# A change to a kernel

A Trainium2 kernel in raw Bass. Each change is traced through the code before it is run; then its result is given, and at the end why.

## The inputs

From the reference program:

~~~python
kernel_name = 'mk_macaron_d1_jaxref_r8_4f13b4'
~~~

The reference program's inputs, by name, type and shape:

~~~text
L0_attn_x: float32 [4, 1024, 128]
L0_attn_Wq: float32 [128, 128]
L0_attn_Wk: float32 [128, 128]
L0_attn_Wv: float32 [128, 128]
L0_attn_Wo: float32 [128, 128]
L0_attn_gamma: float32 [128]
L0_attn_beta: float32 [128]
L0_attn_Wg1: float32 [128, 8]
L0_attn_Wg2: float32 [8, 128]
L0_ffn_Wr: float32 [8, 128]
L0_ffn_br: float32 [8]
L0_ffn_W1: float32 [8, 512, 128]
L0_ffn_b1: float32 [8, 512]
L0_ffn_W2: float32 [8, 128, 512]
L0_ffn_b2: float32 [8, 128]
~~~

## The kernel

This version passes the check below. Parts that the changes do not touch are left out, as marked.

~~~python
from collections import namedtuple
from contextlib import ExitStack
import numpy as np
import concourse.bass as bass
from concourse import mybir
F32 = mybir.dt.float32
BF16 = mybir.dt.bfloat16
I32 = mybir.dt.int32
ALU = mybir.AluOpType
ACT = mybir.ActivationFunctionType
AX_X = mybir.AxisListType.X
P = 128
BATCH, SEQ, D = 4, 1024, 128
STEPS = SEQ // P
TOKEN_TILES = BATCH * STEPS
EXPERTS, FF = 8, 512
FB = FF // P
GROUPS = 2
GROUP_STEPS = STEPS // GROUPS
GROUP_TILES = TOKEN_TILES // GROUPS
SLOT_TILES = GROUP_TILES + EXPERTS - 1
LAYER_TILES = GROUPS * SLOT_TILES
# ... lines 23 to 36 left out
for _name, _width in (("ident", P), ("carry_mask", P), ("decay_q", P), ("decay_k", P), ("decay_c", 1),
                      ("upper", P), ("ones", P), ("not_first", EXPERTS * GROUP_TILES),
                      ("prefer", EXPERTS), ("slot_tile", SLOT_TILES), ("token", TOKEN_TILES)):
# ... lines 40 to 44 left out
SLOT_BUFS = 4
ROLL = 2 * SLOT_BUFS
BIAS_W = FF + D
def step(k, it=0):
    return Step(2 * it + k, it + k // 2, k % 2)
def slot(k, it=0):
    return Slot(ROLL * it + k, ROLL // SLOT_BUFS * it + k // SLOT_BUFS, k % SLOT_BUFS, k % 2)
def wait(eng, sem, value):
    if isinstance(value, int) and value <= 0:
        return
    eng.wait_ge(sem, value)
def rolled(eng, body, first, loop_from, loop_to, end, by=2, edge=lambda: None):
    rounds = (loop_to - loop_from) // by
    for k in range(first, loop_from):
        body(k)
    if rounds:
        with eng.Fori(0, rounds) as it:
            edge()
            for k in range(loop_from, loop_from + by):
                body(k, it)
        edge()
    for k in range(loop_from + rounds * by, end):
        body(k)
class Experts:
    def __init__(self, eng, owner, most):
        self.eng, self.owner, self.most, self.regs = eng, owner, most, {}
    def forget(self):
# ... lines 72 to 76 left out
class Chain:
    def __init__(self, eng, sem):
        self.eng, self.sem, self.k = eng, sem, 0
    def link(self, ins):
        self.k += 1
        ins.then_inc(self.sem, 1)
        self.eng.wait_ge(self.sem, self.k)
def build(nc, x, w1t, bias, w2t, wrt, br, wqkv, wg1t, wg2, wo, gamma, beta, decay, const, out):
    with ExitStack() as ctx:
# ... lines 86 to 89 left out
        def sem(name):
            return ctx.enter_context(nc.semaphore(name))
        def by_slot(name, width, dt):
            return [nc.dram_tensor(f"{name}{g}", (SLOT_TILES * P, width), dt, kind="Internal").ap() for g in range(GROUPS)]
# ... lines 94 to 116 left out
        gateT = [sb(f"gateT{i}", [P, BATCH * P]) for i in range(2)]
        outer_all = sb("outer_all", [P, 2 * BATCH * UW])
        outer = [outer_all[:, i * BATCH * UW:(i + 1) * BATCH * UW] for i in range(2)]
        zeros = outer_all[:, 0:SLOT_TILES * D]
        slot_y = outer_all[:, 0:LAYER_TILES * D]
# ... lines 122 to 136 left out
        onehot = sb("onehot", [P, GROUP_TILES * EXPERTS])
        onehot_bf = sb("onehot_bf", [P, GROUP_TILES * EXPERTS], BF16)
        total = sb("total", [P, GROUP_TILES * EXPERTS])
        upto = sb("upto", [P, GROUP_TILES * EXPERTS])
        place = sb("place", [P, GROUP_TILES * EXPERTS])
        pick = place
        best = sb("best", [P, GROUP_TILES])
# ... lines 144 to 146 left out
        ended = sb("ended", [1, SLOT_TILES * EXPERTS])
        slot_of_f = sb("slot_of_f", [P, GROUP_TILES])
        owner_f = sb("owner_f", [1, SLOT_TILES])
        owner = [sb(f"owner{l}", [1, LAYER_TILES], I32) for l in range(LAYERS)]
        owner_bias = [sb(f"owner_bias{l}", [1, LAYER_TILES], I32) for l in range(LAYERS)]
        slot_of = [sb(f"slot_of{u}", [P, GROUP_TILES], I32) for u in range(UNITS)]
        token = sb("token", [P, TOKEN_TILES], I32)
        token_of = sb("token_of", [P, LAYER_TILES], I32)
        AHEAD, OUTPUT, ROUTED = 0, BATCH, 2 * BATCH
        LN_W = max(3 * BATCH, GROUP_TILES)
# ... lines 157 to 160 left out
        bank = [pb(f"bank{i}") for i in range(8)]
        def cst(name, rows=P):
            a, w = CONST[name]
            return const_sb[0:rows, a:a + w]
        ident = cst("ident")
        per_batch = lambda ap, w=D: ap.rearrange("p (b d) -> p b d", b=BATCH)
        of_step = lambda t, s, w=BATCH * D: t[:, bass.ds(s.n * w, w)]
        x_loaded = [sem(f"x_loaded{c}") for c in range(STEPS)]
        const_loaded, decay_loaded = sem("const_loaded"), sem("decay_loaded")
        router_loaded, attn_w_loaded, expert_w_loaded = sem("router_loaded"), sem("attn_w_loaded"), sem("expert_w_loaded")
        zeroed, slots_cleared = sem("zeroed"), sem("slots_cleared")
        bf_ready, wg_ready, wg_copied = sem("bf_ready"), sem("wg_ready"), sem("wg_copied")
        token_ready, no_token, tokens_cleared = sem("token_ready"), sem("no_token"), sem("tokens_cleared")
        by_layer = lambda name: [sem(f"{name}{l}") for l in range(LAYERS)]
        by_unit = lambda name: [sem(f"{name}{u}") for u in range(UNITS)]
        rn_done, rnT_ready, rnT_copied, rows_kept = sem("rn_done"), sem("rnT_ready"), sem("rnT_copied"), sem("rows_kept")
        logits_ready, logits_added = sem("logits_ready"), sem("logits_added")
        logits_added0 = [sem(f"logits_added0_{g}") for g in range(GROUPS)]
        ln_chain0 = [sem(f"ln_chain0_{g}") for g in range(GROUPS)]
# ... lines 180 to 183 left out
        fetched = [sem(f"fetched{c}") for c in range(STEPS)]
        slot_loaded = [[sem(f"slot_loaded{l}_{b}") for b in range(SLOT_BUFS)] for l in range(LAYERS)]
        slotT_ready, slotT_copied, up_done, b1_added, hT_ready, hT_copied, down_done, b2_added = (
            by_layer("slotT_ready"), by_layer("slotT_copied"), by_layer("up_done"), by_layer("b1_added"),
            by_layer("hT_ready"), by_layer("hT_copied"), by_layer("down_done"), by_layer("b2_added"))
        y_stored = [sem(f"y_stored{g}") for g in range(GROUPS)]
        res_stored, y_scattered = sem("res_stored"), sem("y_scattered")
        ln_chain, ln_ready, xn_done, xnT_ready, xnT_copied = (
            sem("ln_chain"), sem("ln_ready"), sem("xn_done"), sem("xnT_ready"), sem("xnT_copied"))
        qkv_ready, qkv_done, gate_ready, gate_done = sem("qkv_ready"), sem("qkv_done"), sem("gate_ready"), sem("gate_done")
        outer_done, kd_done, qT_ready, qdT_done = sem("outer_done"), sem("kd_done"), sem("qT_ready"), sem("qdT_done")
        state_ready, qS_done, o_in_done = sem("state_ready"), sem("qS_done"), sem("o_in_done")
        inter_ready, o_done, delta_ready, delta_masked, carry_done = (
            sem("inter_ready"), sem("o_done"), sem("delta_ready"), sem("delta_masked"), sem("carry_done"))
        on_done, onT_ready, onT_copied, gated, wo_ready, res_done = (
# ... lines 199 to 216 stand in the diff
            at = b * 3 * D + half * w * HD
            k_ = qkv[n % 2][:, at + D:at + D + w * HD].unsqueeze(2).to_broadcast([P, w * HD, HD])
            v_ = (qkv[n % 2][:, at + 2 * D:at + 2 * D + w * HD].rearrange("p (h e) -> p h e", e=HD)
                  .unsqueeze(2).to_broadcast([P, w, HD, HD]))
            u_ = outer[n % 2][:, b * UW + half * w * UH:b * UW + (half + 1) * w * UH]
            return eng.tensor_tensor(u_.rearrange("p (h d e) -> p h d e", d=HD, e=HD),
# ... lines 223 to 225 left out
        def _(sp):
# ... lines 227 to 236 left out
            for g in range(GROUPS):
                sp.dma_start(slot_tokens[g].rearrange("(p t) o -> p (t o)", p=P),
                             token_of[:, 0:SLOT_TILES]).then_inc(tokens_cleared, 16)
            AHEAD_LOADS = 5
            def experts(l):
                def load(s, g):
                    wait(sp, slotT_ready[l], s.n - SLOT_BUFS + 1)
                    sp.dma_start(slot_x[s.buf], slots_in[g][bass.ds((s.n - g * SLOT_TILES) * P, P), :]).then_inc(slot_loaded[l][s.buf], 16)
                def store(t, g):
                    sp.wait_ge(b2_added[l], t + 1)
                    sp.dma_start(slots_out[g][bass.ds((t - g * SLOT_TILES) * P, P), :],
                                 slot_y[:, bass.ds(t * D, D)]).then_inc(y_stored[g], 16)
                def load_tokens(g):
                    u = GROUPS * l + g
                    sp.wait_ge(tokens_sorted[u], 16 * GROUP_TILES)
                    sp.dma_start(token_of[:, g * SLOT_TILES:(g + 1) * SLOT_TILES],
                                 slot_tokens[g].rearrange("(t p) o -> p (t o)", p=P),
                                 allow_slow_non_contiguous=True).then_inc(tokens_loaded[u], 16)
                def move(k, it=0):
# ... lines 256 to 259 left out
                    if k + AHEAD_LOADS < LAYER_TILES:
                        load(slot(k + AHEAD_LOADS, it), int(k + AHEAD_LOADS >= SLOT_TILES))
                    if l == 0:
                        if k >= 0:
                            store(slot(k, it).n, int(k >= SLOT_TILES))
                sp.wait_ge(rows_sorted[GROUPS * l], 16 * GROUP_TILES)
                rolled(sp, move, -AHEAD_LOADS, SLOT_BUFS if l == 0 else SLOT_TILES - AHEAD_LOADS, SLOT_TILES - AHEAD_LOADS,
                       SLOT_TILES - AHEAD_LOADS, by=ROLL)
                sp.wait_ge(rows_sorted[GROUPS * l + 1], 16 * GROUP_TILES)
                rolled(sp, move, SLOT_TILES - AHEAD_LOADS, SLOT_TILES, LAYER_TILES - AHEAD_LOADS, LAYER_TILES, by=ROLL)
                if l == 1:
                    load_tokens(1)
            experts(0)
# ... lines 273 to 278 left out
            experts(1)
            sp.wait_ge(res_stored, 16 * STEPS)
            sp.wait_ge(y_scattered, 16 * LAYER_TILES)
        @block.gpsimd
        def _(pool):
# ... lines 284 to 286 left out
            def sort_rows(u):
# ... lines 288 to 291 left out
                for t in range(GROUP_TILES):
                    at = (u % GROUPS * GROUP_TILES + t) * D
# ... lines 294 to 296 left out
            def sort_tokens(u):
                pool.wait_ge(token_ready, 1)
                pool.wait_ge(tokens_cleared, 16 * GROUPS)
                for t in range(GROUP_TILES):
                    at = u % GROUPS * GROUP_TILES + t
# ... lines 302 to 304 left out
            def fetch(g, first, end):
                pool.wait_ge(y_stored[g], 16 * SLOT_TILES)
                for t in range(first, end):
                    at = (g * GROUP_TILES + t) * D
# ... lines 309 to 312 left out
            def scatter(g, first, end):
                pool.wait_ge(res_stored, 16 * STEPS)
                pool.wait_ge(tokens_loaded[GROUPS + g], 16)
                for t in range(first, end):
                    pool.wait_ge(b2_added[1], t + 1)
# ... lines 318 to 321 left out
            def decay_keys(n):
                pool.wait_ge(qkv_done, BATCH * (n + 1))
                wait(pool, delta_ready, n - 1)
                pool.tensor_tensor(per_batch(kd[n % 2][:, :]),
                                   qkv[n % 2][:, :].rearrange("p (b w) -> p b w", b=BATCH)[:, :, D:2 * D],
                                   cst("decay_k").unsqueeze(1).to_broadcast([P, BATCH, D]), ALU.mult).then_inc(kd_done, 1)
            def update_carry(n):
                pool.wait_ge(carry_done, n + 1)
                pool.tensor_tensor(carry_aged[:, :], carry[:, :], cst("decay_c").to_broadcast([P, BATCH * D]),
                                   ALU.mult).then_inc(carry_aged_done, 1)
                pool.wait_ge(carry_aged_done, n + 1)
                pool.wait_ge(delta_masked, n + 1)
# ... lines 334 to 345 left out
            fetch(0, 0, GROUP_TILES)
            share = GROUP_TILES // 4
            for n in range(STEPS):
                if n == 0:
                    pool.wait_ge(y_stored[1], 16 * SLOT_TILES)
# ... lines 351 to 362 left out
            scatter(0, EARLY_SCATTERS, SLOT_TILES)
            scatter(1, SLOT_TILES, LAYER_TILES)
        @block.scalar
        def _(act):
            act.dma_start(const_sb[:, :], const).then_inc(const_loaded, 16)
# ... lines 368 to 387 left out
                nc.scalar.activation(rnT[par][:, :], src[:, :], ACT.Copy).then_inc(rnT_copied, 1)
            def expert_pass(l):
                def slotT_copy(t, par):
                    act.wait_ge(slotT_ready[l], t + 1)
                    wait(act, up_done[l], t - 1)
                    nc.scalar.activation(slotT[par], slotT_bank[:, 0:P], ACT.Copy).then_inc(slotT_copied[l], 1)
                def relu_copy(t, par):
# ... lines 395 to 401 stand in the diff
                    10: lambda: keep_rows(9), 11: lambda: route_copy(STEPS + 7, 1, bank[4])})
                def copies(k, it=0):
                    if k in between:
                        between[k]()
                    if k < LAYER_TILES:
                        slotT_copy(2 * it + k, k % 2)
                    if k >= 2:
# ... lines 409 to 415 stand in the diff
                nc.scalar.activation(xnT[s.par][:, :], bank[5][:, :], ACT.Copy).then_inc(xnT_copied, 1)
                wait(act, qS_done, PAIRS * (s.n - 1))
                wait(act, outer_done, 2 * (s.n - 1) - 1)
                if s.n == 2:
                    act.wait_ge(first_outer_done, 1)
                wait(act, kd_done, s.n - 1)
                wait(act, delta_ready, s.n - 1)
                for b in range(BATCH):
                    act.wait_ge(qkv_ready, BATCH * s.n + b + 1)
                    nc.scalar.activation(qkv[s.par][:, b * 3 * D:(b + 1) * 3 * D], bank[3 + b % 2][:, 0:3 * D],
                                         ACT.Silu).then_inc(qkv_done, 1)
            def gate_tanh(s):
                act.wait_ge(gate_ready, s.n + 1)
                wait(act, gated, s.n - 1)
                nc.scalar.activation(gateT[s.par][:, :], bank[6][:, :], ACT.Tanh, scale=0.5).then_inc(gate_done, 1)
# ... lines 431 to 434 left out
            def output_copy(k):
                act.wait_ge(onT_ready, k)
                wait(act, gated, k - 1)
                nc.scalar.activation(o_nT[:, :], bank[3][:, :], ACT.Identity, bias=gb_sb[:, 1:2],
                                     scale=gb_sb[:, 0:1]).then_inc(onT_copied, 1)
            def normalise_routed(k):
                s = step(k - 2)
                act.wait_ge(ln_ready, ln_turn(k) + 1)
                wait(act, rnT_ready, STEPS + s.n - 1)
                normalise(rn[s.par], res_tile(s), k % 2, ROUTED, rn_done)
            def keep_rows(k):
                s = step(k - 2)
                act.wait_ge(rn_done, BATCH * (s.n + 1))
                nc.scalar.activation(of_step(normed, s), rn[s.par][:, :], ACT.Copy).then_inc(rows_kept, 1)
# ... lines 449 to 458 stand in the diff
                if 0 <= k - 3:
                    route_copy(STEPS + k - 3, step(k - 3).par, bank[4])
                if k >= 0:
                    gate_tanh(step(k))
                    act.wait_ge(ln_ready, ln_turn(k) + 1)
                if 0 <= k - 1:
                    normalise_output(k)
                if 0 <= k and k + 2 < STEPS:
                    normalise_ahead(k + 2, k % 2, AHEAD)
# ... lines 468 to 470 left out
                    normalise_routed(k)
                    keep_rows(k)
            def normalise_step(r):
                for b in range(BATCH):
                    t = (r - GROUP_STEPS) * BATCH + b
                    at = slice((r * BATCH + b) * D, (r * BATCH + b + 1) * D)
# ... lines 477 to 482 stand in the diff
            act.wait_ge(rows_kept, GROUP_STEPS)
            normalise_step(GROUP_STEPS)
            for r in range(GROUP_STEPS, STEPS):
                if r + 1 < STEPS:
                    normalise_step(r + 1)
                route_copy(r, r % 2, bank[r % 2])
            act.wait_ge(wg_ready, 1)
            nc.scalar.activation(wg_sb[:, :], bank[7][:, 0:D], ACT.Copy).then_inc(wg_copied, 1)
# ... lines 491 to 496 left out
        def _(dve):
# ... lines 498 to 533 left out
            def route_stats(g):
# ... lines 535 to 539 left out
                for i in range(SMALL + 1):
                    small(i, 0, GROUP_TILES, g, ln_chain0[g], 0, ln_chain0[g])
            def normalise_first_group():
                dve.wait_ge(ln_chain0[0], SMALL + 2)
                for t in range(GROUP_TILES):
# ... lines 545 to 548 left out
            def add_router_bias(at, src, tiles, added):
                n = tiles * EXPERTS
                nc.vector.tensor_tensor(
                    logits[:, bass.ds(at, n)].rearrange("p (b e) -> p b e", e=EXPERTS),
                    src[:, 0:n].rearrange("p (b e) -> p b e", e=EXPERTS),
                    br_sb[:, :].unsqueeze(1).to_broadcast([P, tiles, EXPERTS]), ALU.add).then_inc(added, 1)
            chains = [Chain(dve, route_chain[u]) for u in range(UNITS)]
            n_counts = GROUP_TILES * EXPERTS
# ... lines 557 to 559 left out
            def route_choose(u):
                chain, g, n = chains[u], u % GROUPS, n_counts
                if u < GROUPS:
                    dve.wait_ge(logits_added0[g], 1)
                else:
                    dve.wait_ge(logits_added, (g + 1) * GROUP_STEPS)
                spread = lambda t: t[:, :].unsqueeze(2).to_broadcast([P, GROUP_TILES, EXPERTS])
                lg, pk = by_tile(logits[:, g * n:(g + 1) * n]), by_tile(pick[:, :])
                chain.link(nc.vector.tensor_reduce(best[:, :], lg, AX_X, ALU.max))
                chain.link(nc.vector.tensor_tensor(pk, lg, spread(best), ALU.is_equal))
                chain.link(nc.vector.tensor_tensor(pk, pk, cst("prefer").unsqueeze(1).to_broadcast(
                    [P, GROUP_TILES, EXPERTS]), ALU.mult))
                chain.link(nc.vector.tensor_reduce(best[:, :], pk, AX_X, ALU.max))
                chain.link(nc.vector.tensor_tensor(as_tile(onehot), pk, spread(best), ALU.is_equal))
                nc.vector.tensor_copy(onehot_bf[:, :], onehot[:, :]).then_inc(onehot_ready[u], 1)
            def route_read_counts(u):
                dve.wait_ge(counts_ready[u], 1)
                nc.vector.tensor_copy(place[:, :], counts_bank[:, 0:n_counts])
                nc.vector.tensor_copy(total[:, :], counts_bank[:, n_counts:2 * n_counts]).then_inc(counts_read[u], 1)
            def route_count(u):
                chain = chains[u]
                dve.wait_ge(counts_read[u], 1)
                chain.link(nc.vector.tensor_tensor_scan(upto[:, :], cst("not_first"), total[:, :], 0.0, ALU.mult, ALU.add))
                chain.link(nc.vector.tensor_scalar(tiles_e[:, :], by_expert(upto)[:, :, GROUP_TILES - 1], P / 2 - 0.5,
                                                   1.0 / P, ALU.add, ALU.mult))
                chain.link(nc.vector.tensor_scalar(tiles_e[:, :], tiles_e[:, :], ROUND, -ROUND, ALU.add, ALU.add))
                chain.link(nc.vector.tensor_tensor_scan(ends_e[:, :], cst("ones")[:, 0:EXPERTS], tiles_e[:, :], 0.0,
                                                        ALU.mult, ALU.add))
            def route_place(u):
                chain = chains[u]
                nc.vector.tensor_tensor(base_e[:, :], ends_e[:, :], tiles_e[:, :], ALU.subtract)
                chain.link(nc.vector.tensor_tensor(place[:, :], place[:, :], upto[:, :], ALU.add))
                chain.link(nc.vector.tensor_tensor(place[:, :], place[:, :], total[:, :], ALU.subtract))
                chain.link(nc.vector.scalar_tensor_tensor(out=by_expert(place), in0=base_e[:, :].unsqueeze(2).to_broadcast(
                    [P, EXPERTS, GROUP_TILES]), scalar=float(P), in1=by_expert(place), op0=ALU.mult, op1=ALU.add))
                chain.link(nc.vector.tensor_tensor(place[:, :], place[:, :], onehot[:, :], ALU.mult))
                chain.link(nc.vector.tensor_reduce(slot_of_f[:, :], as_tile(place), AX_X, ALU.add))
                nc.vector.tensor_copy(slot_of[u][:, :], slot_of_f[:, :]).then_inc(slots_known[u], 1)
            def route_owners(u):
                chain, g = chains[u], u % GROUPS
                ended_v = ended[:, :].rearrange("p (j e) -> p j e", e=EXPERTS)
                chain.link(nc.vector.tensor_tensor(ended_v, ends_e[0:1, :].unsqueeze(1).to_broadcast([1, SLOT_TILES, EXPERTS]),
                                                   cst("slot_tile", 1).unsqueeze(2).to_broadcast([1, SLOT_TILES, EXPERTS]),
                                                   ALU.is_le))
                chain.link(nc.vector.tensor_reduce(owner_f[:, :], ended_v, AX_X, ALU.add))
                chain.link(nc.vector.tensor_scalar(owner_f[:, :], owner_f[:, :], float(EXPERTS - 1), None, ALU.min))
                nc.vector.tensor_scalar(owner_bias[u // GROUPS][:, g * SLOT_TILES:(g + 1) * SLOT_TILES], owner_f[:, :],
                                        float(BIAS_W), None, ALU.mult)
                nc.vector.tensor_scalar(owner[u // GROUPS][:, g * SLOT_TILES:(g + 1) * SLOT_TILES], owner_f[:, :], float(FF), None,
                                        ALU.mult).then_inc(owners_known[u], 1)
            def route(u):
                for part in (route_choose, route_read_counts, route_count, route_place, route_owners):
                    part(u)
            def expert_pass(l):
                experts = Experts(dve, owner_bias[l], (EXPERTS - 1) * BIAS_W)
                def add_b1(t, par, e):
                    dve.wait_ge(up_done[l], t + 1)
                    wait(dve, hT_ready[l], t - 1)
                    nc.vector.tensor_tensor(h_pre[par][:, :], up_bank[:, :], biases[:, bass.ds(e, FF)],
                                            ALU.add).then_inc(b1_added[l], 1)
                def add_b2(t, par, e):
                    dve.wait_ge(down_done[l], t + 1)
                    nc.vector.scalar_tensor_tensor(out=slot_y[:, bass.ds(t * D, D)], in0=down_bank[:, 0:D], scalar=0.5,
                                                   in1=biases[:, bass.ds(e + FF, D)], op0=ALU.mult,
                                                   op1=ALU.add).then_inc(b2_added[l], 1)
# ... lines 625 to 631 stand in the diff
                        3: lambda: router_bias(5), 4: lambda: gate(step(7)), 6: lambda: residual_stats(9),
                        7: lambda: (turn_small(9, 0, 6, ROUTED, ROUTED + BATCH), router_bias(6)),
                        8: lambda: turn_small(9, 6, SMALL + 1, ROUTED, ROUTED + BATCH),
                        13: lambda: (router_bias(7), route_choose(3)), 14: lambda: route_read_counts(3),
                        15: lambda: route_count(3), 16: lambda: route_place(3), 17: lambda: route_owners(3)}
                def sums(k, it=0):
                    if k in between:
                        between[k]()
                    if k < LAYER_TILES:
                        s = slot(k, it)
                        add_b1(s.n, s.par, experts.of(s, k))
                        if k + 1 < LAYER_TILES and k + 1 not in pass_edges(l):
                            experts.of(slot(k + 1, it), k + 1)
                    if k >= 2:
                        s = slot(k - 2, it)
                        add_b2(s.n, s.par, experts.of(s, k - 2))
# ... lines 648 to 654 stand in the diff
                wait(dve, inter_ready, s.n - 1)
                nc.vector.tensor_tensor(per_batch(qdT[s.par][:, :]), per_batch(bank[5][:, :]),
                                        cst("decay_q").unsqueeze(1).to_broadcast([P, BATCH, P]),
                                        ALU.mult).then_inc(qdT_done, 1)
            def times_q(s, h):
                q_ = qkv[s.par][:, :].rearrange("p (b w) -> p b w", b=BATCH)
# ... lines 661 to 663 left out
                nc.vector.tensor_tensor(qS[h % 3][:, :].rearrange("p (b a e) -> p b a e", b=BATCH, e=HD),
                                        bank[h % 3][:, :].rearrange("p (b a e) -> p b a e", b=BATCH, e=HD),
# ... lines 666 to 672 left out
            def join(s):
# ... lines 674 to 677 left out
                nc.vector.tensor_tensor(
                    o_all[:, :].rearrange("p (b h w) -> p b h w", b=BATCH, w=w2),
                    bank[7][:, :].rearrange("p (b h w) -> p b h w", b=BATCH, w=w2),
                    o_in[:, :].rearrange("p (h b w) -> p b h w", b=BATCH, w=w2), ALU.add).then_inc(o_done, 1)
            def mask_delta(s):
                dve.wait_ge(delta_ready, s.n + 1)
                dve.wait_ge(carry_done, s.n + 1)
                nc.vector.tensor_tensor(per_batch(carry_new[:, :]), per_batch(bank[6][:, :]),
                                        cst("carry_mask").unsqueeze(1).to_broadcast([P, BATCH, D]),
                                        ALU.mult).then_inc(delta_masked, 1)
            def gate(s):
                dve.wait_ge(onT_copied, s.n + 1)
                dve.wait_ge(gate_done, s.n + 1)
                wait(dve, wo_ready, s.n)
                nc.vector.scalar_tensor_tensor(out=o_gT[:, :], in0=gateT[s.par][:, :], scalar=1.0, in1=o_nT[:, :],
                                               op0=ALU.add, op1=ALU.mult).then_inc(gated, 1)
            def residual(s):
                dve.wait_ge(wo_ready, s.n + 1)
                nc.vector.scalar_tensor_tensor(out=of_step(res, s), in0=bank[7][:, :], scalar=0.5, in1=of_step(res, s),
                                               op0=ALU.mult, op1=ALU.add).then_inc(res_done, 1)
            res_tile = lambda s: lambda b: res[:, (s * BATCH + b) * D:(s * BATCH + b + 1) * D]
            def first_stats():
# ... lines 700 to 703 left out
            def turn_small(k, first, end, lo, hi):
                for i in range(first, end):
                    small(i, lo, hi, k % 2, ln_chain, ln_turn(k) * (SMALL + 1), ln_ready)
# ... lines 707 to 709 left out
            def residual_stats(k):
                residual(step(k - 2))
                dve.wait_ge(res_done, k - 1)
                tile_stats(ROUTED, res_tile(k - 2)).then_inc(ln_chain, 1)
            def router_bias(s):
                dve.wait_ge(logits_ready, STEPS + s + 1)
                add_router_bias(s * BATCH * EXPERTS, bank[4], BATCH, logits_added)
            def first_outer():
# ... lines 718 to 720 left out
                last.then_inc(first_outer_done, 1)
            def attention(k):
                here = step(k)
                if k >= 0:
# ... lines 725 to 733 left out
                    if 0 <= k - 2:
                        residual_stats(k)
                        cols.append(ROUTED)
# ... lines 737 to 739 left out
                    for h in range(PAIRS):
                        turn_small(k, 2 * h, min(2 * h + 1, SMALL + 1), lo, hi)
                        if h + 1 < PAIRS:
                            times_q(here, h + 1)
                        turn_small(k, 2 * h + 1, min(2 * h + 2, SMALL + 1), lo, hi)
                        sum_d(here, h)
                if k + 1 < STEPS:
                    front(step(k + 1))
# ... lines 748 to 751 left out
                if 0 <= k - 1:
                    gate(step(k - 1))
                if 0 <= k - 3:
                    router_bias(k - 3)
            dve.wait_ge(const_loaded, 16)
            nc.vector.tensor_copy(upper_bf[:, :], cst("upper"))
            nc.vector.tensor_copy(ones_bf[:, :], cst("ones")).then_inc(bf_ready, 1)
            dve.wait_ge(router_loaded, 32)
            nc.vector.tensor_copy(token[:, :], cst("token")).then_inc(token_ready, 1)
            route_stats(0)
            normalise_first_group()
            route_stats(1)
            for g in range(GROUPS):
                dve.wait_ge(logits_ready, (g + 1) * GROUP_STEPS)
                add_router_bias(g * GROUP_TILES * EXPERTS, bank[4 + g], GROUP_TILES, logits_added0[g])
                route(g)
            dve.wait_ge(expert_w_loaded, 48)
            b2_ = biases[:, :].rearrange("p (e w) -> p e w", e=EXPERTS)[:, :, FF:BIAS_W]
            nc.vector.tensor_scalar(b2_, b2_, 0.5, None, ALU.mult).then_inc(b2_halved, 1)
            dve.wait_ge(b2_halved, 1)
            dve.wait_ge(slots_cleared, 16 * GROUPS)
            expert_pass(0)
            for k in TURNS:
                attention(k)
                if k == -1:
                    first_outer()
                if k == ROUTE_TURN:
                    route(2)
            expert_pass(1)
        @block.tensor
        def _(pe):
# ... lines 783 to 787 left out
            def route_product(r, par, dst, at):
                pe.wait_ge(rnT_copied, r + 1)
                for b in range(BATCH):
                    last = mm(dst[:, at + b * EXPERTS:at + (b + 1) * EXPERTS], rnT[par][:, b * P:(b + 1) * P], wr_sb[:, :],
                              start=True, stop=True)
                last.then_inc(logits_ready, 1)
            def route_counts(u):
                pe.wait_ge(onehot_ready[u], 1)
                n = GROUP_TILES * EXPERTS
                mm(counts_bank[:, 0:n], upper_bf[:, :], onehot_bf[:, :], start=True, stop=True)
                mm(counts_bank[:, n:2 * n], ones_bf[:, :], onehot_bf[:, :], start=True, stop=True).then_inc(counts_ready[u], 1)
            def expert_pass(l):
                experts = Experts(pe, owner[l], (EXPERTS - 1) * FF)
                def slot_transpose(s):
                    pe.wait_ge(slot_loaded[l][s.buf], 16 * (s.round + 1))
                    wait(pe, slotT_copied[l], s.n)
                    nc.tensor.transpose(slotT_bank[:, 0:P], slot_x[s.buf], ident).then_inc(slotT_ready[l], 1)
                def up(s, e):
                    pe.wait_ge(slotT_copied[l], s.n + 1)
                    wait(pe, b1_added[l], s.n)
                    mm(up_bank[:, :], slotT[s.par], w1_sb[:, bass.ds(e, FF)],
                       start=True, stop=True).then_inc(up_done[l], 1)
                def h_transpose(s):
                    pe.wait_ge(b1_added[l], s.n + 1)
                    wait(pe, hT_copied[l], s.n)
                    for f in range(FB):
                        last = nc.tensor.transpose(hT_bank[:, f * P:(f + 1) * P],
                                                   h_pre[s.par][:, f * P:(f + 1) * P], ident)
                    last.then_inc(hT_ready[l], 1)
                def down(s, e):
                    pe.wait_ge(hT_copied[l], s.n + 1)
                    wait(pe, b2_added[l], s.n)
                    for f in range(FB):
                        last = mm(down_bank[:, 0:D], h_T[s.par][:, f * P:(f + 1) * P],
                                  w2_sb[:, bass.ds(e + f * D, D)], start=(f == 0), stop=(f == FB - 1))
                    last.then_inc(down_done[l], 1)
                def stages(k, it=0):
                    if 0 <= k < LAYER_TILES:
                        up(slot(k, it), experts.of(slot(k, it), k))
                    if 0 <= k - 2:
                        e_down = experts.of(slot(k - 2, it), k - 2)
                    if k + 1 < LAYER_TILES and k + 1 not in pass_edges(l):
                        experts.of(slot(k + 1, it), k + 1)
                    if 0 <= k - 1 < LAYER_TILES:
                        h_transpose(slot(k - 1, it))
                    if k + 1 < LAYER_TILES:
# ... lines 834 to 857 stand in the diff
                pe.wait_ge(xnT_copied, s.n + 1)
                wait(pe, qkv_done, BATCH * s.n + b - 1)
                if b == 0:
                    wait(pe, onT_copied, s.n - 2)
                if b == 1:
                    wait(pe, logits_added, s.n - 4)
# ... lines 864 to 869 stand in the diff
                if s.n == 0 and h == 0:
                    pe.wait_ge(first_outer_done, 1)
                if s.n > 0 or h >= PAIRS // 2:
                    pe.wait_ge(outer_done, 2 * s.n + h // (PAIRS // 2))
                before = PAIRS * s.n + h - 3 if h >= 3 else PAIRS * (s.n - 1) + 6 + h if h < 2 else PAIRS * (s.n - 1) + 5
                wait(pe, qS_done, before + 1)
                for a in range(2):
                    u = outer[s.par][:, :].rearrange("p (b w) -> p b w", b=BATCH)[:, :, (2 * h + a) * UH:(2 * h + a + 1) * UH]
                    to = bank[h % 3][:, :].rearrange("p (b a w) -> p b a w", b=BATCH, a=2)[:, :, a, :]
                    last = mm(to, decay_sb[:, (2 * h + a) * P:(2 * h + a + 1) * P], u, start=True, stop=True)
                last.then_inc(state_ready, 1)
            def inter_product(s):
                pe.wait_ge(qdT_done, s.n + 1)
                pe.wait_ge(carry_done, s.n + 1)
                wait(pe, res_done, s.n - 1)
                for b in range(BATCH):
                    last = mm(bank[7][:, b * D:(b + 1) * D], qdT[s.par][:, b * P:(b + 1) * P], carry[:, b * D:(b + 1) * D],
                              start=True, stop=True)
                last.then_inc(inter_ready, 1)
            def carry_product(s):
                pe.wait_ge(kd_done, s.n + 1)
                pe.wait_ge(gate_done, s.n + 1)
                for b in range(BATCH):
                    v_ = qkv[s.par][:, b * 3 * D + 2 * D:(b + 1) * 3 * D]
                    last = mm(bank[6][:, b * D:(b + 1) * D], kd[s.par][:, b * D:(b + 1) * D], v_, start=True, stop=True)
                last.then_inc(delta_ready, 1)
            def q_transpose(s):
                pe.wait_ge(qkv_done, BATCH * (s.n + 1))
                transpose4(bank[5], lambda b: qkv[s.par][:, b * 3 * D:b * 3 * D + D], qT_ready)
            def out_transpose(s):
                pe.wait_ge(on_done, BATCH * (s.n + 1))
                wait(pe, onT_copied, s.n)
                transpose4(bank[3], lambda b: o_n[:, b * D:(b + 1) * D], onT_ready)
            def out_product(s):
                pe.wait_ge(gated, s.n + 1)
                pe.wait_ge(o_done, min(s.n + 2, STEPS))
                for b in range(BATCH):
                    last = mm(bank[7][:, b * D:(b + 1) * D], o_gT[:, b * P:(b + 1) * P], wo_sb[:, :], start=True, stop=True)
                last.then_inc(wo_ready, 1)
            def route_transpose(s):
                pe.wait_ge(rn_done, BATCH * (s.n + 1))
                wait(pe, logits_added, s.n)
                transpose4(bank[4], lambda b: rn[s.par][:, b * D:(b + 1) * D], rnT_ready)
            def attention(k):
                cur, nxt = step(k), step(k + 1)
                has_cur, has_nxt = 0 <= k < STEPS, 0 <= k + 1 < STEPS
                for h in range(PAIRS):
                    if has_cur:
                        state_product(cur, h)
# ... lines 919 to 925 stand in the diff
                        if h == BATCH + 2:
                            q_transpose(nxt)
                    if has_cur and h == BATCH + 1:
                        gate_product(cur)
                    if 0 <= k - 3 and h == BATCH + 2:
                        route_transpose(step(k - 3))
# ... lines 932 to 935 left out
                if 0 <= k - 3:
                    s = step(k - 3)
                    route_product(STEPS + s.n, s.par, bank[4], 0)
                if 0 <= k - 1 < STEPS:
                    out_transpose(step(k - 1))
            pe.wait_ge(const_loaded, 16)
            pe.wait_ge(router_loaded, 32)
            for g in range(GROUPS):
                for k in range(GROUP_STEPS + 1):
                    r = g * GROUP_STEPS + k
                    if k < GROUP_STEPS:
                        pe.wait_ge(rows_kept, r + 1)
                        wait(pe, rnT_copied, r - 1)
                        transpose4(bank[r % 2], lambda b: normed[:, (r * BATCH + b) * D:(r * BATCH + b + 1) * D], rnT_ready)
                    if k >= 1:
                        route_product(r - 1, (r - 1) % 2, bank[4 + g], (k - 1) * BATCH * EXPERTS)
                if g == 0:
                    pe.wait_ge(bf_ready, 1)
                    route_counts(0)
            pe.wait_ge(counts_read[0], 1)
            route_counts(1)
            pe.wait_ge(attn_w_loaded, 16 * 6)
            mm(bank[7][:, 0:D], wg1_sb[:, :], wg2_sb[:, :], start=True, stop=True).then_inc(wg_ready, 1)
            pe.wait_ge(expert_w_loaded, 48)
            pe.wait_ge(wg_copied, 1)
            expert_pass(0)
            pe.wait_ge(decay_loaded, 16)
# ... lines 963 to 969 stand in the diff
def head_slopes():
    start = 2.0 ** (-2.0 ** (-(np.log2(HEADS) - 3)))
    s = np.array([start * start ** i for i in range(HEADS)], dtype=np.float32)
    return (s * np.float32(1.0 + 1e-05)).astype(np.float64)
def constants():
    s, i = head_slopes(), np.arange(P, dtype=np.float64)
    diff = i[None, :] - i[:, None]
# ... lines 977 to 979 left out
    parts = {
# ... lines 981 to 984 left out
        "decay_c": np.exp(-per_row[:, None] * P),
        "upper": diff > 0,
        "ones": np.ones((P, P)),
        "not_first": np.tile((np.arange(EXPERTS * GROUP_TILES) % GROUP_TILES != 0)[None, :], (P, 1)),
        "prefer": np.tile((EXPERTS - np.arange(EXPERTS))[None, :], (P, 1)),
        "token": i[:, None] + P * (np.arange(STEPS)[:, None] + STEPS * np.arange(BATCH)[None, :]).reshape(1, -1),
        "slot_tile": np.tile(np.arange(SLOT_TILES)[None, :], (P, 1)),
# ... lines 992 to 1023 left out
~~~

## The check

Each version is built for the chip and then run in the instruction-level simulator with its race detector on. The run must end, and the outputs must be finite and agree with the reference within bounds. A version can fail by a data race, a semaphore race, a deadlock, NaN or inf, wrong values, a read of memory that it has not written, or a refusal by the build. The simulator fills memory that was never written with NaN and refuses most reads of bytes that still belong to an earlier tile. The race detector takes semaphore waits and drains, with what follows from them, as order. Queue order serves between TensorE's matmuls and transposes, except in the row-tile case below; on another engine it does not order a compute instruction's write after an earlier compute instruction's read, whatever the distance. It also counts as data races, when nothing orders them, two engines on one PSUM bank and 32-partition quadrant, reads included; two matmuls from different row tiles of one tiling mode into one bank and quadrant; and two Pool instructions in which different Q7 cores both read or both write the same 16 partitions, the cores being counted from each operand's start partition. A wait on an engine's compute instruction covers its earlier compute instructions. Most reads of SBUF or PSUM bytes last written under another tensor's name are refused, padding included.

## Change 1, to the kernel above

~~~diff
--- before.py
+++ after.py
@@ -199,18 +199,18 @@
             sem("on_done"), sem("onT_ready"), sem("onT_copied"), sem("gated"),
             sem("wo_ready"), sem("res_done"))
         b2_halved, carry_aged_done = sem("b2_halved"), sem("carry_aged_done")
-        first_outer_done = sem("first_outer_done")
+        first_outer_done, table_loaded = sem("first_outer_done"), sem("table_loaded")
         TURNS = range(-1, STEPS)
         ln_turn = lambda k: max(k + 1, 0)
         LAST_RES_AT = 4
         EARLY_SCATTERS = 8
         ROUTE_TURN = GROUP_STEPS - 1 + 3
-        slotT_bank, up_bank, hT_bank, down_bank = bank[0], bank[1], bank[2], bank[5]
-        counts_bank = bank[6]
+        slotT_bank, up_bank, hT_bank, down_bank = bank[0], bank[1], bank[2], bank[6]
+        counts_bank = bank[5]
         SECOND_ROLL = SLOT_TILES - 3
         FIRST_ROLL = [2 * SLOT_BUFS, SECOND_ROLL]
-        ROLL_END = SECOND_ROLL + (LAYER_TILES - 1 - SECOND_ROLL) // ROLL * ROLL
-        pass_edges = lambda l: ([FIRST_ROLL[l] + ROLL] if l == 0 else []) + [FIRST_ROLL[l], SECOND_ROLL, SECOND_ROLL + ROLL, ROLL_END]
+        ROLL_END = [SECOND_ROLL + 2 * ROLL, SECOND_ROLL + 3 * ROLL]
+        pass_edges = lambda l: ([FIRST_ROLL[l] + ROLL] if l == 0 else []) + [FIRST_ROLL[l], SECOND_ROLL, SECOND_ROLL + ROLL, ROLL_END[l]]
         SMALL = 11
         def outer_product(eng, n, half, b):
             w = HEADS // 2
@@ -395,7 +395,8 @@
                     act.wait_ge(hT_ready[l], t + 1)
                     wait(act, down_done[l], t - 1)
                     nc.scalar.activation(h_T[par][:, :], hT_bank[:, :], ACT.Relu).then_inc(hT_copied[l], 1)
-                between = ({LAYER_TILES: first_ahead} if l == 0 else {
+                k0 = ROLL_END[0] + 5
+                between = ({k0: lambda: first_ahead(0), k0 + 2: lambda: first_ahead(1)} if l == 0 else {
                     1: lambda: route_copy(STEPS + 5, 1, bank[4]), 2: lambda: normalise_output(8),
                     3: lambda: output_copy(8), 4: lambda: normalise_routed(8), 5: lambda: keep_rows(8),
                     6: lambda: route_copy(STEPS + 6, 0, bank[4]), 9: lambda: normalise_routed(9),
@@ -409,7 +410,7 @@
                         relu_copy(2 * it + k - 2, k % 2)
                 if l == 1:
                     act.wait_ge(carry_done, STEPS)
-                rolled(act, copies, 0, 4 if l == 0 else 12, LAYER_TILES, LAYER_TILES + 2)
+                rolled(act, copies, 0, 4 if l == 0 else 12, ROLL_END[0] if l == 0 else LAYER_TILES, LAYER_TILES + 2)
             def attn_front(s):
                 act.wait_ge(xnT_ready, s.n + 1)
                 wait(act, gate_ready, s.n - 1)
@@ -449,10 +450,9 @@
             def normalise_ahead(n, par, col):
                 wait(act, xnT_ready, n - 1)
                 normalise(xn[n % 2], res_tile(step(n)), par, col, xn_done)
-            def first_ahead():
+            def first_ahead(n):
                 act.wait_ge(ln_ready, 1)
-                normalise_ahead(0, 0, 0)
-                normalise_ahead(1, 0, BATCH)
+                normalise_ahead(n, 0, n * BATCH)
             def attention(k):
                 if k + 1 < STEPS:
                     attn_front(step(k + 1))
@@ -477,6 +477,9 @@
                     last = nc.scalar.activation(normed[:, at], res[:, at], ACT.Identity, bias=shift[1][:, t:t + 1],
                                                 scale=rstd[1][:, t:t + 1])
                 last.then_inc(rows_kept, 1)
+            act.wait_ge(const_loaded, 16)
+            nc.scalar.activation(gateT[0][:, 0:1], cst("decay_c"), ACT.Silu).then_inc(table_loaded, 1)
+            act.wait_ge(table_loaded, 1)
             for r in range(GROUP_STEPS):
                 route_copy(r, r % 2, bank[r % 2])
             act.wait_ge(ln_chain0[1], SMALL + 2)
@@ -625,7 +628,9 @@
                 both = (OUTPUT, ROUTED + BATCH)
                 if l == 0:
                     chain_at = lambda first, end: lambda: turn_small(-2, first, end, 0, 2 * BATCH)
-                    between = {ROLL_END: first_stats, ROLL_END + 1: chain_at(0, 5), ROLL_END + 2: chain_at(5, SMALL + 1)}
+                    k0 = ROLL_END[0]
+                    between = {k0: first_stats, k0 + 1: chain_at(0, 3), k0 + 2: chain_at(3, 6), k0 + 3: chain_at(6, 9),
+                               k0 + 4: chain_at(9, SMALL + 1)}
                 else:
                     between = {
                         0: lambda: (output_stats(8), residual_stats(8), turn_small(8, 0, SMALL + 1, *both)),
@@ -648,7 +653,7 @@
                 dve.wait_ge(owners_known[GROUPS * l], 1)
                 rolled(dve, sums, 0, FIRST_ROLL[l], SLOT_TILES, SLOT_TILES - 3, by=ROLL, edge=experts.forget)
                 dve.wait_ge(owners_known[GROUPS * l + 1], 1)
-                rolled(dve, sums, SLOT_TILES - 3, SLOT_TILES - 3, LAYER_TILES - 1, LAYER_TILES + 2, by=ROLL,
+                rolled(dve, sums, SECOND_ROLL, SECOND_ROLL, ROLL_END[l], LAYER_TILES + 2, by=ROLL,
                        edge=experts.forget)
             def front(s):
                 dve.wait_ge(qT_ready, s.n + 1)
@@ -834,24 +839,24 @@
                         slot_transpose(slot(k + 1, it))
                     if 0 <= k - 2:
                         down(slot(k - 2, it), e_down)
-                    if l == 1 and k in between:
+                    if k in between:
                         between[k]()
                 route = lambda s: route_product(STEPS + s, s % 2, bank[4], 0)
-                between = {
-                    -1: lambda: (out_product(step(6)), route_transpose(step(5))), 1: lambda: route(5),
+                between = {LAYER_TILES: lambda: norm_transpose(step(0))} if l == 0 else {
+                    0: lambda: route(5),
                     2: lambda: out_transpose(step(7)), 5: lambda: (out_product(step(7)), route_transpose(step(6))),
                     6: lambda: route(6), 10: lambda: route_transpose(step(7)), 11: lambda: route(7),
                     13: lambda: route_counts(3)}
                 if l == 1:
+                    out_product(step(6))
+                    route_transpose(step(5))
                     pe.wait_ge(qS_done, STEPS * PAIRS)
                 pe.wait_ge(owners_known[GROUPS * l], 1)
                 rolled(pe, stages, -1, FIRST_ROLL[l], SLOT_TILES, SLOT_TILES - 3, by=ROLL, edge=experts.forget)
                 pe.wait_ge(owners_known[GROUPS * l + 1], 1)
-                rolled(pe, stages, SLOT_TILES - 3, SLOT_TILES - 3, LAYER_TILES - 1, LAYER_TILES + 2, by=ROLL, edge=experts.forget)
+                rolled(pe, stages, SECOND_ROLL, SECOND_ROLL, ROLL_END[l], LAYER_TILES + 2, by=ROLL, edge=experts.forget)
             def norm_transpose(s):
                 pe.wait_ge(xn_done, BATCH * (s.n + 1))
-                if s.n == 0:
-                    pe.wait_ge(b2_added[0], LAYER_TILES)
                 wait(pe, qdT_done, s.n)
                 transpose4(bank[5], lambda b: xn[s.par][:, b * D:(b + 1) * D], xnT_ready)
             def project(s, b):
@@ -864,6 +869,8 @@
                 mm(bank[3 + b % 2][:, 0:3 * D], xnT[s.par][:, b * P:(b + 1) * P], wqkv_sb[:, :],
                    start=True, stop=True).then_inc(qkv_ready, 1)
             def gate_product(s):
+                if s.n == 0:
+                    pe.wait_ge(b2_added[0], LAYER_TILES)
                 wait(pe, delta_masked, s.n)
                 mm(bank[6][:, :], wg_sb[:, :], xnT[s.par][:, :], start=True, stop=True).then_inc(gate_ready, 1)
             def state_product(s, h):
@@ -919,7 +926,7 @@
                     if h == 0 and 0 <= k - 2 < STEPS:
                         out_product(step(k - 2))
                     if has_nxt:
-                        if h == 0:
+                        if h == 0 and k >= 0:
                             norm_transpose(nxt)
                         if 1 <= h <= BATCH:
                             project(nxt, h - 1)
@@ -963,7 +970,7 @@
             for k in TURNS:
                 attention(k)
                 if k == ROUTE_TURN:
-                    pe.wait_ge(delta_masked, k + 1)
+                    pe.wait_ge(qdT_done, k + 2)
                     route_counts(2)
                     pe.wait_ge(counts_read[2], 1)
             expert_pass(1)
~~~

### Trace

1. The hunks, in order.
- Names: adds semaphore `table_loaded`. `down_bank` moves from bank[5] to bank[6] and `counts_bank` from bank[6] to bank[5]. `ROLL_END` becomes a list per layer, and `pass_edges` uses it.
- ScalarE `between` of pass 0: `first_ahead` is split in two, at k0 and k0 + 2.
- ScalarE `rolled`: its loop end becomes `ROLL_END[0]` for layer 0.
- `first_ahead(n)`: one `normalise_ahead` per call, column n * BATCH.
- ScalarE start: waits `const_loaded`, runs a Silu into `gateT[0][:, 0:1]`, and increments and awaits `table_loaded`.
- VectorE `between` of pass 0: `first_stats` at ROLL_END[0], then four pieces of the chain.
- VectorE second `rolled`: end `ROLL_END[l]`.
- TensorE pass: `between` for both layers. `norm_transpose(step(0))` stands at LAYER_TILES of pass 0. The out product of step 6 and the route transpose of step 5 move ahead of the `qS_done` wait. The loop bound changes.
- `norm_transpose`: loses its `b2_added[0]` wait. `gate_product` gains it.
- `attention(-1)` no longer calls `norm_transpose`.
- Route turn: the wait becomes `qdT_done`, k + 2.

2. Loop bounds. GROUP_TILES = 16, SLOT_TILES = 23, LAYER_TILES = 46, ROLL = 8, SECOND_ROLL = 20. The old end was 20 + 25 // 8 * 8 = 44. The new list is [36, 44]. In pass 0, VectorE and TensorE run bodies 20..27 for two rounds (slots 20 to 35), then k = 36..47 unrolled. In pass 1 there are three rounds to 43, then 44..47, as before. ScalarE in pass 0 takes 0..3, sixteen rounds of bodies 4 and 5 (slots 4 to 35), then 36..47. Every slot is visited once. Edges 28 and 36 are in `pass_edges(0)`, so no register is prefetched across the edge where `forget` runs.

3. Does the earlier statistics chain deadlock? VectorE runs `first_stats` at k = 36 and pieces 0-3, 3-6, 6-9, 9-12 at 37..40, all SMALL + 1 = 12 links. By then `add_b2` has issued for slots up to 33, and y_stored[0] needs only slots 0..22. SP's `store` of slot 22 needs b2_added[0] at 23, and the load before it needs a slotT_ready count that TensorE reaches. ScalarE waits for `ln_ready` at k = 41, after VectorE's k = 40 piece, which has no printed need of ScalarE's k = 41. The body of `first_stats` is left out, so its own waits cannot be checked; no printed cycle appears.

4. Silu into `gateT[0]`. The source is const_sb, awaited by `act.wait_ge(const_loaded, 16)`. Width 1 by P rows on both sides is legal for ScalarE. The later writer, `gate_tanh`, is on the same engine and comes after the wait on `table_loaded`. This one is in order.

5. bank[6] as `down_bank`. In pass 0 the last down result is read by `add_b2` for slot 45. The next writer of bank[6] is `gate_product(step(0))`, which now has `pe.wait_ge(b2_added[0], LAYER_TILES)`. In pass 1 the first `down` waits hT_copied[1] at 1. ScalarE issues that after its `gate_tanh` of step 7, and a wait on a compute instruction covers that engine's earlier compute instructions. VectorE's mask reads precede its first `add_b1`, and `h_transpose` waits for b1_added[1]. Closed at both ends.

6. bank[5] as `counts_bank`. Who else writes bank[5]? First, `norm_transpose(0)` at k = 46. Its counts readers ran before VectorE's pass 0, and b1_added[0], which TensorE awaited, covers them. Second, the route turn. At k = 6 the wait is qdT_done at 8, which is VectorE's read of the q transposes for step 7; `front(step(7))` is issued in turn 6. The later `counts_read[2]` wait protects the next use. Pass 1 counts at k = 13 have no other printed bank[5] user. These uses hold.

7. A third writer is in the unchanged opening loop of TensorE: `route_product(r - 1, (r - 1) % 2, bank[4 + g], (k - 1) * BATCH * EXPERTS)`. With g = 1 the destination is bank[5], columns 0..31 for r = 4, up to 96..127 for r = 7. Between the groups TensorE calls `route_counts(0)`, which now writes bank[5] columns 0..127 and 128..255 and increments counts_ready[0]. With counts in bank[6], these never met.

8. What orders VectorE's read of group 0's counts against the product of r = 4? The reads are `nc.vector.tensor_copy(place[:, :], counts_bank[:, 0:n_counts])` and the copy into `total`, after `dve.wait_ge(counts_ready[0], 1)`. Their signal is counts_read[0]. The only printed TensorE wait on it is `pe.wait_ge(counts_read[0], 1)`, and that stands after the whole g loop. In g = 1, k = 0, TensorE waits rows_kept at 5 and rnT_copied at 3, then transposes into bank[0]. In k = 1 it transposes r = 5, waiting rows_kept at 6 and rnT_copied at 4, then `route_product` waits rnT_copied at 5 and writes bank[5] columns 0..31.

9. Could those waits lead back to VectorE's read? rnT_copied is raised by ScalarE's `route_copy(4, ...)`, and rows_kept 5 and 6 by `normalise_step`. ScalarE's step there follows `act.wait_ge(ln_chain0[1], SMALL + 2)`, which comes from `route_stats(1)`. VectorE issues `route_stats(1)` before `route(0)`, so that chain orders nothing after the count read. Some lines of `route_copy` are left out, but its printed role is to copy rnT, and counts_read appears in no printed wait there. The write and the read have no path between them.

10. The read and the write share bank, all four quadrants and columns 0..31. The PSUM page of the Trainium skill says TensorE writes and VectorE reads of one bank and quadrant must be kept apart by semaphore, even on different columns. If the product ran first it would also overwrite the group 0 counts that the copy into `place` reads, giving wrong slots. In time, VectorE's two small copies probably finish before the transposes and ScalarE copies, so the values may survive a run. The missing order does not depend on that.

11. The opposite direction in group 1: `add_router_bias` reads bank[5] for g = 1, and `route_counts(1)` overwrites it only after onehot_ready[1], which VectorE issues later. That direction is ordered.

12. Weighing: loop bounds, warm-up, down bank and the moved transpose hold on the printed lines. The collision in bank[5] during the opening routing is present on every schedule and comes before either expert pass. Corrupted counts are only a timing-dependent result of it. The forecast is that the race detector reports the unordered group 1 router product against VectorE's read of the group 0 counts.

Verdict before the run: it fails with a data race (chance of passing: 4 in 100).

### Result

The version failed with a data race.

~~~text
PsumBankConflict: PSUM bank conflict (core 0): PE WRITE(bank5) and the earlier DVE READ(bank5) both use PSUM bank 5, partitions 0-31, and nothing orders them: the earlier instruction is DVE instruction #88 and engine PE is only synchronized with DVE instructions through #86.
Prior Instruction I-2063 : DVE TensorCopy out=[dt.float32@total_set:[[128, 128], [1, 128]]] in=[dt.float32@bank5_set+128:[[512, 128], [1, 128]]]  update:S[counts_read0]++1
Current Instruction I-5144 :  PE Matmult wait:S[rnT_copied]>=5 out=[dt.float32@bank5_set:[[512, 128], [1, 8]]] in=[dt.float32@wr_sb_set:[[8, 128], [1, 8]], dt.float32@rnT0_set:[[512, 128], [1, 128]]] start_tensor_calc=True stop_tensor_calc=True tile_size=(128, 128) tile_position=(0, 0) 
~~~

## Trying a fix

Steps 7 to 9 found this fault: DVE's copy into `total` raises `counts_read0`, while PE's matmul, waiting only `rnT_copied` at 5, is `route_product(4, ...)` into bank5. Every group 1 product must wait for `counts_read[0]`, so the wait belongs beside that call.

~~~diff
--- before.py
+++ after.py
@@ -956,4 +956,5 @@
                         transpose4(bank[r % 2], lambda b: normed[:, (r * BATCH + b) * D:(r * BATCH + b + 1) * D], rnT_ready)
                     if k >= 1:
+                        wait(pe, counts_read[0], g)
                         route_product(r - 1, (r - 1) % 2, bank[4 + g], (k - 1) * BATCH * EXPERTS)
                 if g == 0:
~~~

For g = 0 the helper emits nothing; for g = 1 TensorE waits for the single increment that follows both count reads. VectorE reaches it through `route(0)`, which needs only group 0 logits and counts, both issued earlier, so no printed cycle arises. Group 1 counts still follow `onehot_ready[1]`. The remaining risk is a later fault behind the moved statistics, bank swaps or transposes, where some waits are left out. Chance of passing: 85 in 100.

The patched version passed the check.

The pass confirms that the wait on `counts_read[0]` closes the reported pair and brings no deadlock; the patched version was not run on a chip. It cures the fault and keeps the whole change. It gives up the freedom of group 1's products to run beside VectorE's two count reads of group 0; the routing after those reads may still overlap the products. The same wait right after `route_counts(0)` would also do, but would hold the r = 4 transposes too. No hunk was tested alone.

## Why change 1 failed

The deciding rule is that a TensorE write and a VectorE read of one PSUM bank and quadrant need an order even where their columns are disjoint, as in the reported pair. The message and the Trainium skill's PSUM page both give it. Before the change the wait on `counts_read[0]` stood equally late; counts in bank[6] protected these lines.

A chip is exposed too: simultaneous access raises `PSUM_COLLISION`, and an early product would overwrite counts that the `place` copy reads.

The trace in hindsight. The forecast was right. Steps 7 to 9 decided it and hold: the third writer of bank[5], the late `counts_read[0]` wait, and no path through `rnT_copied`.

Step 10's columns 0..31 fit all four matmuls of the first product against the `place` copy, columns 0..127. The reported pair is the `total` copy, columns 128..255, against the first matmul, columns 0..7, so it conflicts by bank and quadrant alone.

Step 3 rested on the left-out body of `first_stats`, and step 9 partly on left-out lines of `route_copy`. The message settles the latter: TensorE was synchronized with VectorE only through #86. The patched version keeps the new `ROLL_END` list, the bank[6] down product and the moved `norm_transpose`, and it passed, so these raise no fault together in the simulator.

To carry over. When a PSUM bank alias moves, list every read and write of the new bank, including computed names such as `bank[4 + g]`, and check that any two by different engines in one quadrant are ordered, directly or through other waits, even on disjoint columns.
